# Rescheduling the adjacency-mask production on the Vector engine and the layer-0 aggregate split against the attention score tiles on the Scalar and Vector engines

A Trainium2 kernel in raw Bass, reviewed for correctness before it was run.

## The reference

~~~python
import numpy as np
import jax
import jax.numpy as jnp
def _softmax(x, axis=-1):
    return jax.nn.softmax(x, axis=axis)
def _gelu(x):
    return jax.nn.gelu(x, approximate=True)
def _silu(x):
    return jax.nn.silu(x)
def _sigmoid(x):
    return jax.nn.sigmoid(x)
def _layernorm(x, axis=-1, eps=1e-05):
    m = jnp.mean(x, axis=axis, keepdims=True)
    v = jnp.var(x, axis=axis, keepdims=True)
    return (x - m) / jnp.sqrt(v + eps)
def _scatter_add(tgt, idx, src, axis=0):
    return tgt.at[idx].add(src)
def _segment_sum(src, seg, n):
    return jax.ops.segment_sum(src, seg, n)
kernel_name = 'mk_adj_resnorm_d2_adj_r2_d4aa5c'
def setup_inputs(seed: int=0):
    np.random.seed(seed)
    _w = jnp.asarray
    def _rec_inputs():
        import jax
        import jax.numpy as jnp
        _gk = jax.random.key(seed)
        x = -0.0002928 + 1 * jax.random.normal(jax.random.fold_in(_gk, 1), (16, 512, 128), jnp.float32)
        _a = jax.random.bernoulli(jax.random.fold_in(_gk, 2), 0.015625, (16, 512, 512))
        adj = _a.astype(jnp.int32)
        return (x, adj)
    x, adj = _rec_inputs()
    def _L0_gnn_setup():
        import jax, jax.numpy as jnp
        import numpy as np
        OUT = 128
        NUM_LAYERS = 3
        def _gru_cell(inp, h, w_ih, w_hh, b_ih, b_hh):
            gi = inp @ w_ih.T + b_ih
            gh = h @ w_hh.T + b_hh
            i_r, i_z, i_n = jnp.split(gi, 3, axis=-1)
            h_r, h_z, h_n = jnp.split(gh, 3, axis=-1)
            r = jax.nn.sigmoid(i_r + h_r)
            z = jax.nn.sigmoid(i_z + h_z)
            n = jnp.tanh(i_n + r * h_n)
            return (1.0 - z) * n + z * h
        key = jax.random.key(seed)
        ks = jax.random.split(key, 8)
        B, N, D = (32, 256, 128)
        x = jax.random.normal(ks[0], (B, N, D), dtype=jnp.float32)
        adj = jax.random.randint(ks[1], (B, N, N), 0, 2, dtype=jnp.int32)
        s = 1.0 / np.sqrt(OUT)
        weight = jax.random.uniform(ks[2], (NUM_LAYERS, OUT, OUT), jnp.float32, -s, s)
        w_ih = jax.random.uniform(ks[3], (3 * OUT, OUT), jnp.float32, -s, s)
        w_hh = jax.random.uniform(ks[4], (3 * OUT, OUT), jnp.float32, -s, s)
        b_ih = jax.random.uniform(ks[5], (3 * OUT,), jnp.float32, -s, s)
        b_hh = jax.random.uniform(ks[6], (3 * OUT,), jnp.float32, -s, s)
        return {'x': x, 'adj': adj, 'weight': weight, 'w_ih': w_ih, 'w_hh': w_hh, 'b_ih': b_ih, 'b_hh': b_hh}
    _L0_gnn_all = _L0_gnn_setup()
    _L0_gnn_in = {k: v for k, v in _L0_gnn_all.items() if k in ('weight', 'w_ih', 'w_hh', 'b_ih', 'b_hh')}
    del _L0_gnn_all
    def _L1_gnn_setup():
        import jax, jax.numpy as jnp
        import numpy as np
        B, N, F_IN, F_OUT = (8, 1024, 128, 128)
        ALPHA = 0.2
        NEG_BIG = -9000000000000000.0
        key = jax.random.key(seed)
        k1, k2, k3, k4 = jax.random.split(key, 4)
        x = jax.random.normal(k1, (B, N, F_IN), dtype=jnp.float32)
        adj = jax.random.randint(k2, (B, N, N), 0, 2, dtype=jnp.int32)
        gain = 1.414
        lim_W = gain * np.sqrt(6.0 / (F_IN + F_OUT))
        W = jax.random.uniform(k3, (F_IN, F_OUT), dtype=jnp.float32, minval=-lim_W, maxval=lim_W)
        lim_a = gain * np.sqrt(6.0 / (2 * F_OUT + 1))
        a = jax.random.uniform(k4, (2 * F_OUT, 1), dtype=jnp.float32, minval=-lim_a, maxval=lim_a)
        return {'x': x, 'adj': adj, 'W': W, 'a': a}
    _L1_gnn_all = _L1_gnn_setup()
    _L1_gnn_in = {k: v for k, v in _L1_gnn_all.items() if k in ('W', 'a')}
    del _L1_gnn_all
    return {'x': x, 'adj': adj, 'L0_gnn_weight': _L0_gnn_in['weight'], 'L0_gnn_w_ih': _L0_gnn_in['w_ih'], 'L0_gnn_w_hh': _L0_gnn_in['w_hh'], 'L0_gnn_b_ih': _L0_gnn_in['b_ih'], 'L0_gnn_b_hh': _L0_gnn_in['b_hh'], 'L1_gnn_W': _L1_gnn_in['W'], 'L1_gnn_a': _L1_gnn_in['a']}
def reference(x, adj, L0_gnn_weight, L0_gnn_w_ih, L0_gnn_w_hh, L0_gnn_b_ih, L0_gnn_b_hh, L1_gnn_W, L1_gnn_a):
    import jax
    import jax.numpy as jnp
    def _L0_gnn_ref(x, adj, weight, w_ih, w_hh, b_ih, b_hh):
        import jax, jax.numpy as jnp
        import numpy as np
        OUT = 128
        NUM_LAYERS = 3
        def _gru_cell(inp, h, w_ih, w_hh, b_ih, b_hh):
            gi = inp @ w_ih.T + b_ih
            gh = h @ w_hh.T + b_hh
            i_r, i_z, i_n = jnp.split(gi, 3, axis=-1)
            h_r, h_z, h_n = jnp.split(gh, 3, axis=-1)
            r = jax.nn.sigmoid(i_r + h_r)
            z = jax.nn.sigmoid(i_z + h_z)
            n = jnp.tanh(i_n + r * h_n)
            return (1.0 - z) * n + z * h
        A = (adj != 0).astype(x.dtype)
        h = x
        L = weight.shape[0]
        for i in range(L):
            m = jnp.einsum('bnd,de->bne', h, weight[i])
            aggr = jnp.einsum('bst,bsd->btd', A, m)
            h = _gru_cell(aggr, h, w_ih, w_hh, b_ih, b_hh)
        return h
    def _L1_gnn_ref(x, adj, W, a):
        import jax, jax.numpy as jnp
        import numpy as np
        B, N, F_IN, F_OUT = (8, 1024, 128, 128)
        ALPHA = 0.2
        NEG_BIG = -9000000000000000.0
        h = jnp.einsum('bnf,fo->bno', x, W)
        a1 = a[:F_OUT, 0]
        a2 = a[F_OUT:, 0]
        s1 = h @ a1
        s2 = h @ a2
        e = jax.nn.leaky_relu(s1[:, :, None] + s2[:, None, :], negative_slope=ALPHA)
        att = jnp.where(adj > 0, e, jnp.float32(NEG_BIG))
        att = jax.nn.softmax(att, axis=1)
        h_prime = jnp.einsum('bij,bjo->bio', att, h)
        return jax.nn.elu(h_prime)
    x = _layernorm(x + _L0_gnn_ref(x, adj, L0_gnn_weight, L0_gnn_w_ih, L0_gnn_w_hh, L0_gnn_b_ih, L0_gnn_b_hh), axis=-1)
    x = _layernorm(x + _L1_gnn_ref(x, adj, L1_gnn_W, L1_gnn_a), axis=-1)
    return x
_drawn_inputs = setup_inputs
def setup_inputs(seed=0):
    import zlib
    import numpy as np
    out = dict(_drawn_inputs(seed))
    spreads = {}
    factors = {}
    for name, (base, spread) in spreads.items():
        noise = np.random.default_rng([zlib.crc32(name.encode()), seed]).standard_normal(out[name].shape)
        drawn = base * np.exp(spread * noise) if base else spread * noise
        out[name] = jnp.asarray(drawn.astype(out[name].dtype))
    for name, factor in factors.items():
        out[name] = (out[name] * factor).astype(out[name].dtype)
    return out
~~~

## The kernel before

This version passed the check below.

~~~python
from contextlib import ExitStack
import concourse.bass as bass
from concourse import mybir
def gnn_gat_kernel(nc, x, adj, weight, w_ih, w_hh, b_ih, b_hh, gat_w, gat_a, out):
    f32, f32r, bf16, i32 = mybir.dt.float32, mybir.dt.float32r, mybir.dt.bfloat16, mybir.dt.int32
    ALU, ACT = mybir.AluOpType, mybir.ActivationFunctionType
    B, N, D = x.shape
    P = 128
    NT = N // P
    LAYERS = weight.shape[0]
    GATES = 3
    RING = 5
    LAG = LAYERS
    BIG = float(2 ** 53)
    ALPHA = 0.2
    EPS = 1e-5
    def is_int(t):
        return not isinstance(t, bass.RuntimeValue)
    def has_layer(t, k):
        return not is_int(t) or 0 <= t - k < B
    def has_gat(t):
        return not is_int(t) or 0 <= t - LAG < B
    def had_gat(t):
        return not is_int(t) or has_gat(t - 1)
    def has_nat(t, k):
        return not is_int(t) or 1 <= t <= B
    def slot(t, k):
        q = LAYERS * t - LAYERS + (LAYERS - 1 - k)
        if is_int(t):
            q += (1 if t == 0 else 0) - (1 if t == B + 1 else 0)
        return q
    def turn(t, k):
        return 2 * t - 2 + k
    def split_count(t, k):
        return 2 * t + (1 - k)
    x_t = x.rearrange("b (s p) d -> b p s d", p=P)
    adj_t = adj.rearrange("b (s p) n -> b p s n", p=P)
    out_t = out.rearrange("b (s p) d -> b p s d", p=P)
    ctx = ExitStack()
    with ctx:
        def sb(name, shape, dt=f32):
            return ctx.enter_context(nc.sbuf_tensor(name, shape, dt))
        def sem(name):
            return ctx.enter_context(nc.semaphore(name))
        ident = sb("ident", [P, P])
        ident_r = sb("ident_r", [P, P], f32r)
        mask_eye = sb("mask_eye", [P, P], bf16)
        w_nat = sb("w_nat", [P, LAYERS, D])
        wih_nat = sb("wih_nat", [P, GATES, D])
        whh_nat = sb("whh_nat", [P, GATES, D])
        rows = sb("rows", [8, P])
        cols = sb("cols", [P, 8])
        w_T = sb("w_T", [P, LAYERS, D])
        wih_T = sb("wih_T", [P, GATES * D])
        gatw = sb("gatw", [P, D])
        gatw_T = sb("gatw_T", [P, D])
        a_wide = sb("a_wide", [P, 2, P])
        whh_hi = sb("whh_hi", [P, GATES * D], f32r)
        whh_lo = sb("whh_lo", [P, GATES * D], f32r)
        wc_hi = sb("wc_hi", [P, LAYERS, GATES * D], f32r)
        wc_lo = sb("wc_lo", [P, LAYERS, GATES * D], f32r)
        wa1_hi = sb("wa1_hi", [P, P], f32r)
        wa1_lo = sb("wa1_lo", [P, P], f32r)
        wa2x4 = sb("wa2x4", [P, D])
        half_b = sb("half_b", [P, GATES])
        tick = sb("tick", [P, 8])
        eps = sb("eps", [P, NT])
        minus_half = sb("minus_half", [P, NT])
        x_nat = sb("x_nat", [P, NT, D])
        x_res = sb("x_res", [P, NT, D])
        adj_in = sb("adj_in", [P, NT, N], i32)
        edge = sb("edge", [P, RING, NT, N], f32r)
        off = sb("off", [P, RING, NT, N], bf16)
        hT = sb("hT", [P, LAYERS + 1, N])
        hT_hi = sb("hT_hi", [P, LAYERS, N], f32r)
        hT_lo = sb("hT_lo", [P, LAYERS, N], f32r)
        h_nat = sb("h_nat", [P, LAYERS, 2, NT * D], f32r)
        agg_hi = sb("agg_hi", [P, N], f32r)
        agg_lo = sb("agg_lo", [P, N], f32r)
        hn = sb("hn", [P, N])
        tr = sb("tr", [P, N])
        tz = sb("tz", [P, N])
        t1 = sb("t1", [P, N])
        t2 = sb("t2", [P, N])
        nn = sb("nn", [P, N])
        dd = sb("dd", [P, N])
        ee = sb("ee", [P, N])
        y1 = sb("y1", [P, NT, D])
        y2 = sb("y2", [P, NT, D])
        stats = sb("stats", [P, 2, NT, 6])
        mv = sb("mv", [P, 2, NT, 2])
        var_eps = sb("var_eps", [P, 2, NT])
        rstd = sb("rstd", [P, 2, NT])
        x1 = sb("x1", [P, NT, D])
        x1T_hi = sb("x1T_hi", [P, N], f32r)
        x1T_lo = sb("x1T_lo", [P, N], f32r)
        s2_junk = sb("s2_junk", [P, NT, D])
        s2x4 = sb("s2x4", [P, NT])
        relu4 = sb("relu4", [P, 2, N])
        neg_e = sb("neg_e", [P, 2, N])
        neg_max = sb("neg_max", [P, NT])
        prob = sb("prob", [P, NT, N])
        col_sum = sb("col_sum", [P, NT])
        inv_sum = sb("inv_sum", [P, NT])
        x1_div = sb("x1_div", [P, NT, D])
        yT = sb("yT", [P, N])
        elu_q = sb("elu_q", [P, NT * D])
        elu_e = sb("elu_e", [P, NT * D])
        res = sb("res", [P, NT * D])
        out_nat = sb("out_nat", [P, NT, D])
        def bank(name, n=512, dt=f32):
            return ctx.enter_context(nc.psum_tensor(name, [P, n], dt))
        p_agg = bank("p_agg")
        p_hn = bank("p_hn")
        p_r = bank("p_r")
        p_z = bank("p_z")
        p_in = bank("p_in")
        p_turn = bank("p_turn", 2 * N, f32r)
        p_gat = bank("p_gat")
        p_xT = p_turn[:, 0:N].bitcast(f32)
        p_odd = p_turn[:, N:2 * N].bitcast(f32)
        p_score = [p_gat[:, :], p_odd]
        const_in = sem("const_in")
        made_ident = sem("made_ident")
        made_const = sem("made_const")
        const_turned = sem("const_turned")
        const_kept = sem("const_kept")
        const_mul = sem("const_mul")
        const_hi = sem("const_hi")
        const_lo = sem("const_lo")
        x_in = sem("x_in")
        x_res_in = sem("x_res_in")
        adj_loaded = sem("adj_loaded")
        edge_made = sem("edge_made")
        off_made = sem("off_made")
        x_hi_made = sem("x_hi_made")
        x_lo_made = sem("x_lo_made")
        xT_turned = sem("xT_turned")
        xT_kept = sem("xT_kept")
        xT_hi_made = sem("xT_hi_made")
        xT_lo_made = sem("xT_lo_made")
        agg_done = sem("agg_done")
        agg_hi_made = sem("agg_hi_made")
        agg_lo_made = sem("agg_lo_made")
        hn_done = sem("hn_done")
        hn_kept = sem("hn_kept")
        r_done = sem("r_done")
        in_done = sem("in_done")
        z_done = sem("z_done")
        r_tanh = sem("r_tanh")
        z_tanh = sem("z_tanh")
        t1_made = sem("t1_made")
        t2_made = sem("t2_made")
        n_tanh = sem("n_tanh")
        d_made = sem("d_made")
        e_made = sem("e_made")
        h_made = sem("h_made")
        h_hi_made = sem("h_hi_made")
        h_lo_made = sem("h_lo_made")
        nat_turned = sem("nat_turned")
        nat_kept = sem("nat_kept")
        h3_turned = sem("h3_turned")
        y1_made = sem("y1_made")
        y2_made = sem("y2_made")
        stats_made = [sem(f"stats_made{n}") for n in range(2)]
        var_made = [sem(f"var_made{n}") for n in range(2)]
        eps_added = [sem(f"eps_added{n}") for n in range(2)]
        rstd_made = [sem(f"rstd_made{n}") for n in range(2)]
        x1_made = sem("x1_made")
        x1T_turned = sem("x1T_turned")
        x1T_hi_made = sem("x1T_hi_made")
        x1T_lo_made = sem("x1T_lo_made")
        s2_made = sem("s2_made")
        score_done = sem("score_done")
        relu_done = sem("relu_done")
        nege_made = sem("nege_made")
        exp_done = sem("exp_done")
        inv_made = sem("inv_made")
        div_made = sem("div_made")
        att_done = sem("att_done")
        yT_kept = sem("yT_kept")
        gat_done = sem("gat_done")
        q_made = sem("q_made")
        elu_exp = sem("elu_exp")
        res_made = sem("res_made")
        out_made = sem("out_made")
        stored = sem("stored")
        block = ctx.enter_context(nc.Block())
        def run(eng, iteration):
            for t in range(LAG + 1):
                iteration(t)
            with eng.Fori(LAG + 1, B) as t:
                iteration(t)
            for t in range(B, B + LAG + 1):
                iteration(t)
        @block.sync
        def _(sp):
            def load_adj(b):
                sp.dma_start(adj_in[:, :, :], adj_t[b]).then_inc(adj_loaded, 16)
            sp.dma_start(x_nat[:, :, :], x_t[0]).then_inc(x_in, 16)
            load_adj(0)
            loads = [(w_nat[:, :, :], weight.rearrange("l d e -> d l e")),
                     (wih_nat[:, :, :], w_ih.rearrange("(g p) e -> p g e", p=P)),
                     (whh_nat[:, :, :], w_hh.rearrange("(g p) e -> p g e", p=P)),
                     (rows[0:3, :], b_ih.rearrange("(g p) -> g p", p=P)),
                     (rows[3:6, :], b_hh.rearrange("(g p) -> g p", p=P)),
                     (rows[6:8, :], gat_a.rearrange("(g p) o -> g (p o)", p=P)),
                     (gatw[:, :], gat_w)]
            for dst, src in loads:
                sp.dma_start(dst, src).then_inc(const_in, 16)
            def store(b):
                sp.wait_ge(out_made, b + 1)
                sp.dma_start(out_t[b], out_nat[:, :, :]).then_inc(stored, 16)
            def iteration(t):
                if has_layer(t + 1, 0):
                    sp.wait_ge(xT_turned, t + 1)
                    sp.wait_ge(x_lo_made, t + 1)
                    sp.dma_start(x_nat[:, :, :], x_t[t + 1]).then_inc(x_in, 16)
                    sp.wait_ge(edge_made, t + 1)
                    sp.wait_ge(off_made, t + 1)
                    load_adj(t + 1)
                if has_gat(t + 1):
                    if not is_int(t) or t - LAG >= 0:
                        sp.wait_ge(y1_made, t - LAG + 1)
                    sp.dma_start(x_res[:, :, :], x_t[t + 1 - LAG]).then_inc(x_res_in, 16)
                if not is_int(t) or t - LAG >= 1:
                    store(t - LAG - 1)
            for t in range(LAG + 1):
                iteration(t)
            with sp.Fori(LAG + 1, B - 1) as t:
                iteration(t)
            for t in range(B - 1, B + LAG):
                iteration(t)
            store(B - 1)
            sp.wait_ge(stored, 16 * B)
        @block.gpsimd
        def _(pool):
            nc.gpsimd.memset(ident[:, :], 0.0).then_inc(made_ident, 1)
            nc.gpsimd.memset(mask_eye[:, :], 0.0).then_inc(made_ident, 1)
            pool.wait_ge(made_ident, 2)
            for m, v in ((ident, 1.0), (mask_eye, -BIG)):
                nc.gpsimd.affine_select(out=m[:, :], in_=m[:, :], compare_op=ALU.not_equal, fill=v, base=0,
                                        pattern=[[-1, P]], channel_multiplier=1).then_inc(made_ident, 1)
            nc.gpsimd.memset(minus_half[:, :], -0.5).then_inc(made_ident, 1)
            nc.gpsimd.memset(eps[:, :], EPS).then_inc(made_ident, 1)
            pool.wait_ge(made_ident, 6)
            def root(which, count):
                nc.gpsimd.tensor_tensor(var_eps[:, which, :], mv[:, which, :, 1], eps[:, :], ALU.add)\
                    .then_inc(eps_added[which], 1)
                pool.wait_ge(eps_added[which], count)
                return nc.gpsimd.tensor_tensor(rstd[:, which, :], var_eps[:, which, :], minus_half[:, :], ALU.pow)
            def iteration(t):
                b = t - LAG
                if has_gat(t):
                    pool.wait_ge(var_made[0], b + 1)
                    root(0, b + 1).then_inc(rstd_made[0], 1)
                if had_gat(t):
                    pool.wait_ge(var_made[1], b)
                    root(1, b).then_inc(rstd_made[1], 1)
            iteration(LAG)
            with pool.Fori(LAG + 1, B + LAG) as t:
                iteration(t)
            iteration(B + LAG)
        @block.tensor
        def _(pe):
            def split_product(dst, w_hi, w_lo, r_hi, r_lo, start, stop):
                nc.tensor.matmul(dst, w_lo, r_hi, start=start, stop=False)
                nc.tensor.matmul(dst, w_hi, r_lo, start=False, stop=False)
                return nc.tensor.matmul(dst, w_hi, r_hi, start=False, stop=stop)
            pe.wait_ge(made_ident, 5)
            pe.wait_ge(const_in, 16 * 7)
            for k in range(LAYERS):
                nc.tensor.transpose(p_agg[:, k * P:(k + 1) * P], w_nat[:, k, :], ident[:, :])
            nc.tensor.transpose(p_agg[:, 3 * P:4 * P], gatw[:, :], ident[:, :]).then_inc(const_turned, 1)
            for g in range(GATES):
                nc.tensor.transpose(p_hn[:, g * P:(g + 1) * P], wih_nat[:, g, :], ident[:, :])
            nc.tensor.transpose(p_hn[:, 3 * P:3 * P + 8], rows[:, :], ident[0:8, 0:8]).then_inc(const_turned, 1)
            for g in range(GATES):
                last = nc.tensor.transpose(p_r[:, g * P:(g + 1) * P], whh_nat[:, g, :], ident[:, :])
            last.then_inc(const_turned, 1)
            pe.wait_ge(const_kept, 6)
            for k, dst in enumerate((p_z, p_in, p_gat)):
                nc.tensor.matmul(dst[:, 0:GATES * D], w_T[:, k, :], wih_T[:, :], start=True, stop=True)\
                    .then_inc(const_mul, 1)
            nc.tensor.matmul(p_xT[:, 0:P], gatw_T[:, :], a_wide[:, 0, :], start=True, stop=True)\
                .then_inc(const_mul, 1)
            nc.tensor.matmul(p_odd[:, 0:D], a_wide[:, 1, :], gatw_T[:, :], start=True, stop=True)\
                .then_inc(const_mul, 1)
            pe.wait_ge(const_hi, 6)
            pe.wait_ge(const_lo, 5)
            def layer(t, k, between=None):
                q, b = slot(t, k), t - k
                later = not (is_int(t) and q == 0)
                if k == 0:
                    pe.wait_ge(x_hi_made, b + 1)
                    pe.wait_ge(x_lo_made, b + 1)
                    pe.wait_ge(edge_made, b + 1)
                else:
                    pe.wait_ge(nat_kept, turn(t if k == 1 else t - 1, k - 1) + 1)
                if later:
                    pe.wait_ge(agg_lo_made, q)
                for s in range(NT):
                    for part in (1, 0):
                        last = nc.tensor.matmul(p_agg[:, :], h_nat[:, k, part, s * D:(s + 1) * D],
                                                edge[:, b % RING, s, :],
                                                start=(s == 0 and part == 1), stop=(s == NT - 1 and part == 0))
                last.then_inc(agg_done, 1)
                if k == 0:
                    pe.wait_ge(xT_hi_made, b + 1)
                    pe.wait_ge(xT_lo_made, b + 1)
                h = (hT_hi[:, k, :], hT_lo[:, k, :])
                def w(hi, lo, g):
                    return hi[:, g * D:(g + 1) * D], lo[:, g * D:(g + 1) * D]
                if later:
                    pe.wait_ge(hn_kept, q)
                split_product(p_hn[:, :], *w(whh_hi, whh_lo, 2), *h, True, True).then_inc(hn_done, 1)
                if later:
                    pe.wait_ge(r_tanh, q)
                split_product(p_r[:, :], *w(whh_hi, whh_lo, 0), *h, True, False)
                if later:
                    pe.wait_ge(z_tanh, q)
                split_product(p_z[:, :], *w(whh_hi, whh_lo, 1), *h, True, False)
                if between:
                    between()
                pe.wait_ge(agg_hi_made, q + 1)
                pe.wait_ge(agg_lo_made, q + 1)
                a = (agg_hi[:, :], agg_lo[:, :])
                wc = (wc_hi[:, k, :], wc_lo[:, k, :])
                split_product(p_r[:, :], *w(*wc, 0), *a, False, True).then_inc(r_done, 1)
                if later:
                    pe.wait_ge(t2_made, q)
                if k == LAYERS - 1 and had_gat(t):
                    pe.wait_ge(res_made, t - LAG)
                split_product(p_in[:, :], *w(*wc, 2), *a, True, True).then_inc(in_done, 1)
                split_product(p_z[:, :], *w(*wc, 1), *a, False, True).then_inc(z_done, 1)
            def to_nat(t, k):
                src = t - 1 if k == 0 else t
                pe.wait_ge(h_hi_made, split_count(src, k))
                pe.wait_ge(h_lo_made, split_count(src, k))
                if k == 0:
                    if not is_int(t) or t >= 2:
                        pe.wait_ge(nat_kept, turn(t - 1, 1) + 1)
                    else:
                        pe.wait_ge(xT_lo_made, t)
                else:
                    if has_layer(t, 0):
                        pe.wait_ge(xT_lo_made, t + 1)
                    pe.wait_ge(nat_kept, turn(t, 0) + 1)
                    if has_gat(t):
                        pe.wait_ge(nege_made, NT * (t - LAG) + NT)
                for part, src_T in ((0, hT_hi), (1, hT_lo)):
                    for s in range(NT):
                        last = nc.tensor.transpose(p_turn[:, part * N + s * P:part * N + (s + 1) * P],
                                                   src_T[:, k + 1, s * P:(s + 1) * P], ident_r[:, :])
                last.then_inc(nat_turned, 1)
            def scores(t, tiles):
                b = t - LAG
                if tiles[0] == 0:
                    pe.wait_ge(x1T_hi_made, b + 1)
                    pe.wait_ge(x1T_lo_made, b + 1)
                    if has_nat(t, 0):
                        pe.wait_ge(nat_kept, turn(t, 0) + 1)
                for j in tiles:
                    if j >= 2:
                        pe.wait_ge(nege_made, NT * b + j - 1)
                    dst = p_score[j % 2]
                    split_product(dst, wa1_hi[:, :], wa1_lo[:, :], x1T_hi[:, :], x1T_lo[:, :], True, False)
                    for s in range(NT):
                        last = nc.tensor.matmul(dst[:, s * P:(s + 1) * P],
                                                off[:, b % RING, s, j * P:(j + 1) * P], mask_eye[:, :],
                                                start=False, stop=(s == NT - 1))
                    last.then_inc(score_done, 1)
            def iteration(t):
                b = t - LAG
                if has_gat(t):
                    pe.wait_ge(h_made, slot(t - 1, 2) + 1)
                    if not is_int(t) or b > 0:
                        pe.wait_ge(yT_kept, b)
                    for s in range(NT):
                        last = nc.tensor.transpose(p_gat[:, s * P:(s + 1) * P], hT[:, LAYERS, s * P:(s + 1) * P],
                                                   ident[:, :])
                    last.then_inc(h3_turned, 1)
                if has_layer(t, 2):
                    layer(t, 2, (lambda: to_nat(t, 0)) if has_nat(t, 0) else None)
                elif has_nat(t, 0):
                    to_nat(t, 0)
                if has_gat(t):
                    pe.wait_ge(x1_made, b + 1)
                    for s in range(NT):
                        last = nc.tensor.transpose(p_gat[:, s * P:(s + 1) * P], x1[:, s, :], ident[:, :])
                    last.then_inc(x1T_turned, 1)
                if has_layer(t, 1):
                    layer(t, 1, (lambda: scores(t, (0, 1))) if has_gat(t) else None)
                elif has_gat(t):
                    scores(t, (0, 1))
                if has_layer(t, 0):
                    pe.wait_ge(x_in, 16 * (t + 1))
                    if has_nat(t, 0):
                        pe.wait_ge(nat_kept, turn(t, 0) + 1)
                    for s in range(NT):
                        last = nc.tensor.transpose(p_xT[:, s * P:(s + 1) * P], x_nat[:, s, :], ident[:, :])
                    last.then_inc(xT_turned, 1)
                if has_gat(t):
                    scores(t, (2, 3))
                if has_layer(t, 0):
                    layer(t, 0)
                if has_gat(t):
                    pe.wait_ge(div_made, b + 1)
                    pe.wait_ge(exp_done, NT * b + NT)
                    for j in range(NT):
                        last = nc.tensor.matmul(p_gat[:, :], x1_div[:, j, :], prob[:, j, :],
                                                start=(j == 0), stop=(j == NT - 1))
                    last.then_inc(att_done, 1)
                if has_nat(t, 1):
                    to_nat(t, 1)
                if has_gat(t):
                    pe.wait_ge(yT_kept, b + 1)
                    if has_layer(t, 0):
                        pe.wait_ge(t2_made, slot(t, 0) + 1)
                    for s in range(NT):
                        last = nc.tensor.matmul(p_in[:, s * D:(s + 1) * D], yT[:, s * P:(s + 1) * P], gatw[:, :],
                                                start=True, stop=True)
                    last.then_inc(gat_done, 1)
            run(pe, iteration)
        @block.scalar
        def _(act):
            act.wait_ge(const_turned, 1)
            nc.scalar.activation(w_T[:, :, :], p_agg[:, 0:3 * P].rearrange("p (l d) -> p l d", l=LAYERS),
                                 ACT.Identity).then_inc(const_kept, 1)
            nc.scalar.activation(gatw_T[:, :], p_agg[:, 3 * P:4 * P], ACT.Identity).then_inc(const_kept, 1)
            act.wait_ge(const_turned, 2)
            nc.scalar.activation(wih_T[:, :], p_hn[:, 0:GATES * D], ACT.Identity).then_inc(const_kept, 1)
            nc.scalar.activation(cols[:, :], p_hn[:, 3 * P:3 * P + 8], ACT.Identity).then_inc(const_kept, 1)
            act.wait_ge(const_turned, 3)
            nc.scalar.activation(whh_hi[:, :], p_r[:, 0:GATES * D], ACT.Identity).then_inc(const_hi, 1)
            for k, src in enumerate((p_z, p_in, p_gat)):
                act.wait_ge(const_mul, k + 1)
                nc.scalar.activation(wc_hi[:, k, :], src[:, 0:GATES * D], ACT.Identity).then_inc(const_hi, 1)
            act.wait_ge(const_mul, 4)
            nc.scalar.activation(wa1_hi[:, :], p_xT[:, 0:P], ACT.Identity).then_inc(const_hi, 1)
            act.wait_ge(const_mul, 5)
            nc.scalar.activation(wa2x4[:, :], p_odd[:, 0:D], ACT.Identity, scale=4.0).then_inc(const_hi, 1)
            act.wait_ge(made_const, 3)
            act.wait_ge(const_kept, 6)
            def agg_part(t, k):
                act.wait_ge(agg_done, slot(t, k) + 1)
                nc.scalar.activation(agg_hi[:, :], p_agg[:, :], ACT.Identity).then_inc(agg_hi_made, 1)
            def gate_hn(t, k):
                q = slot(t, k)
                act.wait_ge(hn_done, q + 1)
                if not (is_int(t) and q == 0):
                    act.wait_ge(t1_made, q)
                nc.scalar.activation(hn[:, :], p_hn[:, :], ACT.Identity, bias=half_b[:, 2:3], scale=0.5)\
                    .then_inc(hn_kept, 1)
            def gate_r(t, k):
                act.wait_ge(r_done, slot(t, k) + 1)
                nc.scalar.activation(tr[:, :], p_r[:, :], ACT.Tanh, bias=half_b[:, 0:1], scale=0.5)\
                    .then_inc(r_tanh, 1)
            def gate_z(t, k):
                q = slot(t, k)
                act.wait_ge(z_done, q + 1)
                if not (is_int(t) and q == 0):
                    act.wait_ge(e_made, q)
                nc.scalar.activation(tz[:, :], p_z[:, :], ACT.Tanh, bias=half_b[:, 1:2], scale=0.5)\
                    .then_inc(z_tanh, 1)
            def gate_n(t, k):
                q = slot(t, k)
                act.wait_ge(t2_made, q + 1)
                if not (is_int(t) and q == 0):
                    act.wait_ge(h_made, q)
                nc.scalar.activation(nn[:, :], t2[:, :], ACT.Tanh, bias=cols[:, 2:3]).then_inc(n_tanh, 1)
            def split_h(t, k):
                act.wait_ge(h_made, slot(t, k) + 1)
                nc.scalar.activation(hT_hi[:, k + 1, :], hT[:, k + 1, :], ACT.Identity).then_inc(h_hi_made, 1)
            def keep_nat(t, k):
                act.wait_ge(nat_turned, turn(t, k) + 1)
                nc.scalar.activation(h_nat[:, k + 1, :, :],
                                     p_turn[:, :].bitcast(f32).rearrange("p (h n) -> p h n", h=2), ACT.Identity)\
                    .then_inc(nat_kept, 1)
            def relu_tile(b, j):
                act.wait_ge(score_done, NT * b + j + 1)
                if j >= 2:
                    act.wait_ge(nege_made, NT * b + j - 1)
                nc.scalar.activation(relu4[:, j % 2, :], p_score[j % 2], ACT.Relu,
                                     bias=s2x4[:, j:j + 1], scale=4.0).then_inc(relu_done, 1)
            def exp_tile(b, j):
                act.wait_ge(nege_made, NT * b + j + 1)
                nc.scalar.activation(prob[:, j, :], neg_e[:, j % 2, :], ACT.Exp, bias=neg_max[:, j:j + 1],
                                     scale=-1.0, accum_out=col_sum[:, j:j + 1]).then_inc(exp_done, 1)
            def elu(b):
                act.wait_ge(gat_done, b + 1)
                nc.scalar.activation(elu_q[:, :], p_in[:, :], ACT.Relu, scale=-1.0).then_inc(q_made, 1)
                act.wait_ge(q_made, b + 1)
                nc.scalar.activation(elu_e[:, :], elu_q[:, :], ACT.Exp, scale=-1.0).then_inc(elu_exp, 1)
            def iteration(t):
                b = t - LAG
                if had_gat(t):
                    elu(b - 1)
                if has_layer(t, 2):
                    agg_part(t, 2)
                    gate_hn(t, 2)
                    gate_r(t, 2)
                if has_nat(t, 0):
                    keep_nat(t, 0)
                if has_layer(t, 2):
                    gate_z(t, 2)
                if has_gat(t):
                    act.wait_ge(x1T_turned, b + 1)
                    nc.scalar.activation(x1T_hi[:, :], p_gat[:, :], ACT.Identity).then_inc(x1T_hi_made, 1)
                if has_layer(t, 2):
                    gate_n(t, 2)
                if has_layer(t, 1):
                    agg_part(t, 1)
                    gate_hn(t, 1)
                if has_layer(t, 0):
                    act.wait_ge(x_in, 16 * (t + 1))
                    if not is_int(t) or t >= 1:
                        act.wait_ge(agg_done, slot(t - 1, 0) + 1)
                    nc.scalar.activation(h_nat[:, 0, 0, :].rearrange("p (s d) -> p s d", s=NT), x_nat[:, :, :],
                                         ACT.Identity).then_inc(x_hi_made, 1)
                if has_gat(t):
                    act.wait_ge(s2_made, b + 1)
                    relu_tile(b, 0)
                    relu_tile(b, 1)
                if has_layer(t, 1):
                    gate_r(t, 1)
                if has_gat(t):
                    exp_tile(b, 0)
                if has_layer(t, 1):
                    gate_z(t, 1)
                if has_gat(t):
                    exp_tile(b, 1)
                if has_layer(t, 1):
                    gate_n(t, 1)
                if has_layer(t, 0):
                    act.wait_ge(xT_turned, t + 1)
                    if not is_int(t) or t >= 1:
                        act.wait_ge(d_made, slot(t - 1, 0) + 1)
                    nc.scalar.activation(hT_hi[:, 0, :], p_xT, ACT.Identity).then_inc(xT_hi_made, 1)
                if has_gat(t):
                    relu_tile(b, 2)
                if has_layer(t, 0):
                    act.wait_ge(xT_lo_made, t + 1)
                    nc.scalar.activation(hT[:, 0, :], p_xT, ACT.Identity).then_inc(xT_kept, 1)
                if has_gat(t):
                    relu_tile(b, 3)
                if has_layer(t, 0):
                    agg_part(t, 0)
                if has_gat(t):
                    exp_tile(b, 2)
                if has_layer(t, 0):
                    gate_hn(t, 0)
                if has_gat(t):
                    exp_tile(b, 3)
                if has_layer(t, 1):
                    split_h(t, 1)
                if has_layer(t, 0):
                    gate_r(t, 0)
                    gate_z(t, 0)
                    gate_n(t, 0)
                if has_gat(t):
                    act.wait_ge(att_done, b + 1)
                    nc.scalar.activation(yT[:, :], p_gat[:, :], ACT.Identity).then_inc(yT_kept, 1)
                if has_nat(t, 1):
                    keep_nat(t, 1)
                if has_layer(t, 0):
                    split_h(t, 0)
            run(act, iteration)
        @block.vector
        def _(dve):
            dve.wait_ge(made_ident, 5)
            nc.vector.tensor_copy(ident_r[:, :], ident[:, :]).then_inc(made_const, 1)
            dve.wait_ge(const_kept, 4)
            for g in range(2):
                nc.vector.tensor_copy(a_wide[:, g, :], cols[:, 6 + g:7 + g].broadcast_to([P, P]))\
                    .then_inc(const_kept, 1)
            nc.vector.tensor_tensor(t1[:, 0:2], cols[:, 0:2], cols[:, 3:5], ALU.add).then_inc(made_const, 1)
            nc.vector.tensor_scalar(half_b[:, 2:3], cols[:, 5:6], 0.5, None, ALU.mult)
            dve.wait_ge(made_const, 2)
            nc.vector.tensor_scalar(half_b[:, 0:2], t1[:, 0:2], 0.5, None, ALU.mult).then_inc(made_const, 1)
            dve.wait_ge(const_hi, 1)
            nc.vector.tensor_tensor(whh_lo[:, :], p_r[:, 0:GATES * D], whh_hi[:, :].bitcast(f32), ALU.subtract)\
                .then_inc(const_lo, 1)
            for k, src in enumerate((p_z, p_in, p_gat)):
                dve.wait_ge(const_hi, k + 2)
                nc.vector.tensor_tensor(wc_lo[:, k, :], src[:, 0:GATES * D], wc_hi[:, k, :].bitcast(f32),
                                        ALU.subtract).then_inc(const_lo, 1)
            dve.wait_ge(const_hi, 5)
            nc.vector.tensor_tensor(wa1_lo[:, :], p_xT[:, 0:P], wa1_hi[:, :].bitcast(f32), ALU.subtract)\
                .then_inc(const_lo, 1)
            dve.wait_ge(const_hi, 6)
            def agg_part(t, k):
                q = slot(t, k)
                dve.wait_ge(agg_hi_made, q + 1)
                nc.vector.tensor_tensor(agg_lo[:, :], p_agg[:, :], agg_hi[:, :].bitcast(f32), ALU.subtract)\
                    .then_inc(agg_lo_made, 1)
            def make_t1(t, k):
                q = slot(t, k)
                dve.wait_ge(hn_kept, q + 1)
                dve.wait_ge(r_tanh, q + 1)
                nc.vector.scalar_tensor_tensor(t1[:, :], tr[:, :], 1.0, hn[:, :], ALU.add, ALU.mult)\
                    .then_inc(t1_made, 1)
            def make_t2(t, k):
                q = slot(t, k)
                dve.wait_ge(t1_made, q + 1)
                dve.wait_ge(in_done, q + 1)
                if not (is_int(t) and q == 0):
                    dve.wait_ge(n_tanh, q)
                nc.vector.tensor_tensor(t2[:, :], p_in[:, :], t1[:, :], ALU.add).then_inc(t2_made, 1)
            def make_d(t, k):
                q = slot(t, k)
                dve.wait_ge(n_tanh, q + 1)
                if k == 0:
                    dve.wait_ge(xT_kept, t + 1)
                nc.vector.tensor_tensor(dd[:, :], hT[:, k, :], nn[:, :], ALU.subtract).then_inc(d_made, 1)
            def make_e(t, k):
                q = slot(t, k)
                dve.wait_ge(d_made, q + 1)
                dve.wait_ge(z_tanh, q + 1)
                nc.vector.scalar_tensor_tensor(ee[:, :], tz[:, :], 1.0, dd[:, :], ALU.add, ALU.mult)\
                    .then_inc(e_made, 1)
            def make_h(t, k):
                q = slot(t, k)
                dve.wait_ge(e_made, q + 1)
                nc.vector.scalar_tensor_tensor(hT[:, k + 1, :], ee[:, :], 0.5, nn[:, :], ALU.mult, ALU.add)\
                    .then_inc(h_made, 1)
            def split_h(t, k):
                dve.wait_ge(h_hi_made, split_count(t, k))
                nc.vector.tensor_tensor(hT_lo[:, k + 1, :], hT[:, k + 1, :], hT_hi[:, k + 1, :].bitcast(f32),
                                        ALU.subtract).then_inc(h_lo_made, 1)
            def after_wait(n):
                nc.vector.memset(tick[:, n:n + 1], 0.0)
            def node_stats(which, src):
                for s in range(NT):
                    last = nc.vector.bn_stats(stats[:, which, s, :], src[:, s, :])
                last.then_inc(stats_made[which], 1)
            def moments(which, b):
                dve.wait_ge(stats_made[which], b + 1)
                after_wait(which)
                for s in range(NT):
                    last = nc.vector.bn_aggr(mv[:, which, s, :], stats[:, which, s, :])
                last.then_inc(var_made[which], 1)
            def normalize(which, dst, src, tiles):
                for s in tiles:
                    last = nc.vector.tensor_scalar(dst[:, s, :], src[:, s, :], mv[:, which, s, 0:1],
                                                   rstd[:, which, s:s + 1], ALU.subtract, ALU.mult)
                return last
            def neg_e_tile(b, j):
                dve.wait_ge(relu_done, NT * b + j + 1)
                if j >= 2:
                    dve.wait_ge(exp_done, NT * b + j - 1)
                after_wait(2 + j)
                nc.vector.tensor_tensor_reduce(neg_e[:, j % 2, :], p_score[j % 2], relu4[:, j % 2, :],
                                               -ALPHA, 3e38, ALU.add, ALU.min, neg_max[:, j:j + 1])\
                    .then_inc(nege_made, 1)
            def iteration(t):
                b = t - LAG
                if has_layer(t, 0):
                    dve.wait_ge(adj_loaded, 16 * (t + 1))
                    nc.vector.tensor_scalar(edge[:, t % RING, :, :], adj_in[:, :, :], 0.0, None, ALU.not_equal)\
                        .then_inc(edge_made, 1)
                if has_gat(t):
                    dve.wait_ge(h3_turned, b + 1)
                    dve.wait_ge(x_res_in, 16 * (b + 1))
                    nc.vector.tensor_tensor(y1[:, :, :], p_gat[:, :].rearrange("p (s d) -> p s d", s=NT),
                                            x_res[:, :, :], ALU.add).then_inc(y1_made, 1)
                if had_gat(t):
                    dve.wait_ge(q_made, b)
                    nc.vector.scalar_tensor_tensor(res[:, :], p_in[:, :], 0.0,
                                                   x1[:, :, :].rearrange("p s d -> p (s d)"),
                                                   ALU.max, ALU.add).then_inc(res_made, 1)
                if has_gat(t):
                    dve.wait_ge(y1_made, b + 1)
                    node_stats(0, y1)
                if has_layer(t, 2):
                    agg_part(t, 2)
                if has_gat(t):
                    moments(0, b)
                if had_gat(t):
                    dve.wait_ge(elu_exp, b)
                    dve.wait_ge(res_made, b)
                    nc.vector.scalar_tensor_tensor(y2[:, :, :].rearrange("p s d -> p (s d)"), elu_e[:, :], -1.0,
                                                   res[:, :], ALU.add, ALU.add).then_inc(y2_made, 1)
                if had_gat(t):
                    dve.wait_ge(y2_made, b)
                    node_stats(1, y2)
                if has_gat(t):
                    dve.wait_ge(rstd_made[0], b + 1)
                    if had_gat(t):
                        dve.wait_ge(res_made, b)
                    normalize(0, x1, y1, range(NT)).then_inc(x1_made, 1)
                if has_layer(t, 2):
                    make_t1(t, 2)
                if has_layer(t, 2):
                    make_t2(t, 2)
                if has_gat(t):
                    dve.wait_ge(x1_made, b + 1)
                    for s in range(NT):
                        last = nc.vector.tensor_tensor_reduce(s2_junk[:, s, :], x1[:, s, :], wa2x4[:, :], 1.0, 0.0,
                                                              ALU.mult, ALU.add, s2x4[:, s:s + 1])
                    last.then_inc(s2_made, 1)
                if has_gat(t):
                    dve.wait_ge(x1T_hi_made, b + 1)
                    nc.vector.tensor_tensor(x1T_lo[:, :], p_gat[:, :], x1T_hi[:, :].bitcast(f32), ALU.subtract)\
                        .then_inc(x1T_lo_made, 1)
                if has_layer(t, 2):
                    make_d(t, 2)
                if has_layer(t, 1):
                    agg_part(t, 1)
                if has_layer(t, 2):
                    make_e(t, 2)
                if had_gat(t):
                    moments(1, b - 1)
                if has_layer(t, 2):
                    make_h(t, 2)
                if has_layer(t, 0):
                    dve.wait_ge(x_hi_made, t + 1)
                    nc.vector.tensor_tensor(h_nat[:, 0, 1, :].rearrange("p (s d) -> p s d", s=NT), x_nat[:, :, :],
                                            h_nat[:, 0, 0, :].bitcast(f32).rearrange("p (s d) -> p s d", s=NT),
                                            ALU.subtract).then_inc(x_lo_made, 1)
                if has_gat(t):
                    neg_e_tile(b, 0)
                if has_layer(t, 1):
                    make_t1(t, 1)
                if has_gat(t):
                    neg_e_tile(b, 1)
                if has_layer(t, 1):
                    make_t2(t, 1)
                if has_layer(t, 0):
                    nc.vector.tensor_scalar(off[:, t % RING, :, :], adj_in[:, :, :], 0.0, None, ALU.is_le)\
                        .then_inc(off_made, 1)
                if has_layer(t, 0):
                    dve.wait_ge(xT_hi_made, t + 1)
                    nc.vector.tensor_tensor(hT_lo[:, 0, :], p_xT, hT_hi[:, 0, :].bitcast(f32), ALU.subtract)\
                        .then_inc(xT_lo_made, 1)
                if has_layer(t, 1):
                    make_d(t, 1)
                if has_gat(t):
                    neg_e_tile(b, 2)
                if has_layer(t, 0):
                    agg_part(t, 0)
                if has_layer(t, 1):
                    make_e(t, 1)
                if has_gat(t):
                    neg_e_tile(b, 3)
                if has_layer(t, 1):
                    make_h(t, 1)
                if has_gat(t):
                    dve.wait_ge(exp_done, NT * b + NT)
                    nc.vector.reciprocal(inv_sum[:, :], col_sum[:, :]).then_inc(inv_made, 1)
                    dve.wait_ge(inv_made, b + 1)
                    nc.vector.tensor_tensor(x1_div[:, :, :], x1[:, :, :],
                                            inv_sum[:, :].rearrange("p (s o) -> p s o", o=1).broadcast_to([P, NT, D]),
                                            ALU.mult).then_inc(div_made, 1)
                if has_layer(t, 1):
                    split_h(t, 1)
                if has_layer(t, 0):
                    make_t1(t, 0)
                    make_t2(t, 0)
                if had_gat(t):
                    dve.wait_ge(rstd_made[1], b)
                    if not is_int(b) or b >= 2:
                        dve.wait_ge(stored, 16 * (b - 1))
                    normalize(1, out_nat, y2, (0, 1, 2))
                if has_layer(t, 0):
                    make_d(t, 0)
                    make_e(t, 0)
                if had_gat(t):
                    normalize(1, out_nat, y2, (3,)).then_inc(out_made, 1)
                if has_layer(t, 0):
                    make_h(t, 0)
                    split_h(t, 0)
            run(dve, iteration)
_INS = ["x", "adj", "L0_gnn_weight", "L0_gnn_w_ih", "L0_gnn_w_hh", "L0_gnn_b_ih", "L0_gnn_b_hh", "L1_gnn_W",
        "L1_gnn_a"]
def kernel(**inputs):
    import numpy as _np
    import concourse.bacc as _bacc
    from concourse import mybir as _mybir
    from concourse.bass_utils import run_bass_kernel_spmd as _run
    nc = _bacc.Bacc("TRN2", target_bir_lowering=False, num_devices=1)
    arrays, args = {}, []
    for name in _INS:
        a = _np.ascontiguousarray(inputs[name])
        arrays[f"in_{name}"] = a
        args.append(nc.dram_tensor(f"in_{name}", a.shape, _mybir.dt.from_np(a.dtype), kind="ExternalInput").ap())
    shape = arrays["in_x"].shape
    args.append(nc.dram_tensor("out_0", shape, _mybir.dt.float32, kind="ExternalOutput").ap())
    gnn_gat_kernel(nc, *args)
    r = _run(nc, [arrays], core_ids=[0])
    return r.results[0]["out_0"]
~~~

## The change

The kernel pipelines three GRU graph layers and one attention layer over 16 batches, with each engine running its own program under hand-written semaphores. This version makes the 0/1 edge mask of batch t+1 at the end of Vector trip t, through a new helper `make_edge`, so that the next trip starts directly on the residual and layer-2 work. It also takes the layer-0 aggregate split ahead of the fourth score tile on the Scalar engine, and finishes that score tile on the Vector engine before the layer-1 state update. The Vector loop is re-cut so that its dynamic part ends one trip earlier and the last mask is never requested past batch 15.

~~~diff
--- before.py
+++ after.py
@@ -541,12 +541,12 @@
                     relu_tile(b, 2)
                 if has_layer(t, 0):
                     act.wait_ge(xT_lo_made, t + 1)
                     nc.scalar.activation(hT[:, 0, :], p_xT, ACT.Identity).then_inc(xT_kept, 1)
+                if has_layer(t, 0):
+                    agg_part(t, 0)
                 if has_gat(t):
                     relu_tile(b, 3)
-                if has_layer(t, 0):
-                    agg_part(t, 0)
                 if has_gat(t):
                     exp_tile(b, 2)
                 if has_layer(t, 0):
                     gate_hn(t, 0)
@@ -644,8 +644,12 @@
                 for s in tiles:
                     last = nc.vector.tensor_scalar(dst[:, s, :], src[:, s, :], mv[:, which, s, 0:1],
                                                    rstd[:, which, s:s + 1], ALU.subtract, ALU.mult)
                 return last
+            def make_edge(b):
+                dve.wait_ge(adj_loaded, 16 * (b + 1))
+                nc.vector.tensor_scalar(edge[:, b % RING, :, :], adj_in[:, :, :], 0.0, None, ALU.not_equal)\
+                    .then_inc(edge_made, 1)
             def neg_e_tile(b, j):
                 dve.wait_ge(relu_done, NT * b + j + 1)
                 if j >= 2:
                     dve.wait_ge(exp_done, NT * b + j - 1)
@@ -654,12 +658,8 @@
                                                -ALPHA, 3e38, ALU.add, ALU.min, neg_max[:, j:j + 1])\
                     .then_inc(nege_made, 1)
             def iteration(t):
                 b = t - LAG
-                if has_layer(t, 0):
-                    dve.wait_ge(adj_loaded, 16 * (t + 1))
-                    nc.vector.tensor_scalar(edge[:, t % RING, :, :], adj_in[:, :, :], 0.0, None, ALU.not_equal)\
-                        .then_inc(edge_made, 1)
                 if has_gat(t):
                     dve.wait_ge(h3_turned, b + 1)
                     dve.wait_ge(x_res_in, 16 * (b + 1))
                     nc.vector.tensor_tensor(y1[:, :, :], p_gat[:, :].rearrange("p (s d) -> p s d", s=NT),
@@ -738,13 +738,12 @@
                 if has_gat(t):
                     neg_e_tile(b, 2)
                 if has_layer(t, 0):
                     agg_part(t, 0)
+                if has_gat(t):
+                    neg_e_tile(b, 3)
                 if has_layer(t, 1):
                     make_e(t, 1)
-                if has_gat(t):
-                    neg_e_tile(b, 3)
-                if has_layer(t, 1):
                     make_h(t, 1)
                 if has_gat(t):
                     dve.wait_ge(exp_done, NT * b + NT)
                     nc.vector.reciprocal(inv_sum[:, :], col_sum[:, :]).then_inc(inv_made, 1)
@@ -768,10 +767,19 @@
                 if had_gat(t):
                     normalize(1, out_nat, y2, (3,)).then_inc(out_made, 1)
                 if has_layer(t, 0):
                     make_h(t, 0)
+                if not is_int(t) or t + 1 < B:
+                    make_edge(t + 1)
+                if has_layer(t, 0):
                     split_h(t, 0)
-            run(dve, iteration)
+            make_edge(0)
+            for t in range(LAG + 1):
+                iteration(t)
+            with dve.Fori(LAG + 1, B - 1) as t:
+                iteration(t)
+            for t in range(B - 1, B + LAG + 1):
+                iteration(t)
 _INS = ["x", "adj", "L0_gnn_weight", "L0_gnn_w_ih", "L0_gnn_w_hh", "L0_gnn_b_ih", "L0_gnn_b_hh", "L1_gnn_W",
         "L1_gnn_a"]
 def kernel(**inputs):
     import numpy as _np
~~~

## The check

The check is the build for the chip, then a run in the instruction-level simulator with its race detector on. The run must end, and the outputs must be finite and agree with the reference within bounds. The ways it can end:

A. it passes
B. a data race: two accesses to the same memory (SBUF, PSUM or DRAM) that nothing orders, a PSUM bank conflict among them
C. a semaphore race: a wait that different increments can meet, or an increment or clear that is not ordered with a wait and can change what the wait sees
D. deadlock or hang: instructions wait on each other for ever, whether the build finds the cycle, the simulator stops, or the run times out
E. NaN or inf turns up in an output or on the way
F. wrong values: finite, but they differ from the reference by more than the check allows
G. a read of memory that was never written or still holds another tile's data, or an access out of bounds
H. the build refuses the kernel: no space, an operand or instruction that the hardware rules do not allow, or a check of the builder such as low-precision accumulation
I. the chip stops the program with an error

## The review, before the run

Constants: B=16, NT=4, LAG=3, RING=5.

**adj_in (least trusted).** SP writes it. The Vector engine reads it twice, now in different trips: `make_edge(t)` at the end of trip t-1 and `off` in the middle of trip t.
- SP trip t issues `load_adj(t + 1)` only after `sp.wait_ge(edge_made, t + 1)` and `sp.wait_ge(off_made, t + 1)`, so both readers of batch t have finished.
- `off` has no wait of its own, but `make_edge(t)` already waited for `adj_loaded` at 16(t+1) on the same engine. The next load cannot start before `off_made` reaches t+1.
- Only one load is in flight at a time, so a wait on `adj_loaded` cannot be met by parts of two transfers.

**Deadlock around make_edge(t+1).** It waits for `adj_loaded` at 16(t+2).
- SP trip t needs `xT_turned` t+1, `x_lo_made` t+1, `edge_made` t+1 and `off_made` t+1. The Vector part of these comes earlier in trip t or in trip t-1. The PE transposes precede `layer(t, 0)`, whose results the Vector engine has already used.
- SP's store in trip t-1 waits for `out_made` = t-4, which is issued before `make_edge(t)`. SP trip t's own store comes after its load.
- Nothing SP needs lies behind `split_h(t, 0)`, so there is no cycle.

**Trip counts.** `make_edge(0)` runs first, trips 0–3 make 1–4, `dve.Fori(LAG + 1, B - 1)` runs 4–14 and makes 5–15, and `t + 1 < B` stops trip 15. That is 16 increments against 16 loads. Trips 15–19 are static. `slot` has no correction at t=15, so its counts match the PE and Scalar loops, which still run trip 15 dynamically.

**edge ring.** Batch t+1 takes the slot of batch t-4, last read by `layer(t-2, 2)`. The Vector engine learned of that read through `agg_done`, `agg_hi_made` and its own `agg_part(t-2, 2)`. The mask for t=4 overwrites batch 0, read in trip 2. Live batches t-2..t+1 use four of five slots. PE still waits for `edge_made` b+1 before layer 0.

**Scalar reorder.** `agg_part(t, 0)` now precedes `relu_tile(b, 3)`.
- It needs `agg_done`, which PE posts after `scores(t, (2, 3))`. For j=3 those scores wait for `nege_made` 4b+2, met by tile 1.
- PE's layer-0 aggregate needs `agg_lo_made` 3t-1, from the layer-1 split, and nothing from relu tile 3. The Scalar engine cannot block itself.
- `agg_hi` is reused safely: `agg_done` for layer 0 follows layer 1's products on PE. The Trainium skill's TensorE page says matmuls finish in program order.

**Vector reorder.** The order is now neg_e 2, aggregate split, neg_e 3, `make_e`, `make_h`.
- neg_e 3 needs `relu_done` 4b+4, which the Scalar engine posts after `agg_part`, and `exp_done` 4b+2, posted earlier.
- Scalar `exp_tile(b, 2)` needs 4b+3, posted before the Vector aggregate split. `exp_tile(b, 3)` needs neg_e 3. `split_h(t, 1)` needs `make_h(t, 1)`, which follows with its inputs ready.
- `gate_z(t, 0)` still waits for `e_made`. `ee` keeps its same-engine order.

**PSUM.** `p_agg` passes PE, Scalar, Vector, PE under three semaphores. `p_odd` passes PE, relu, neg_e, then `to_nat(t, 1)`, which waits for `nege_made` 4b+4. `p_xT` is kept before `split_h(t, 1)` on the Scalar engine, which `to_nat` awaits. The reorder opens no new overlap on a bank.

**relu4, neg_e, s2x4, neg_max.** Two-deep reuse is held by `nege_made` 4b+j-1 and `exp_done` 4b+j-1. Rewrites in the next trip follow `relu_done` 4b+4 and `exp_done` 4b+4.

**Edge trips.** At t=0 the mask is ready before PE's first wait on `edge_made`. At t=16–18 no layer 0 exists, so the score tiles run in plain order.

**Build and numerics.** `(t + 1) % RING` is the same kind of index as PE's `(t - k) % RING`. No shape, dtype or arithmetic changes.

A 93%, B 2%, C 1%, D 2%, E 0.3%, F 0.5%, G 0.4%, H 0.6%, I 0.2%.

Forecast: A.

## The result

The version passed the check.

## Which parts matter

Each of these was run through the same check:

- the change without its part at lines 545 to 548 (from `if has_gat(t):`) of the kernel before: passed the check
- the change without its part at lines 658 to 661 (from `if has_layer(t, 0):`) of the kernel before: failed with a data race ("RaceCondition: Single-core race (core 0) / WRITE(edge) without proper synchronization with prior op WRITE(edge) which is DVE instruction #12, but this WRITE is only synchronized with DVE instructions through #4. / Prior Instruction I-1870 : DVE TensorScalarPtr wait:S[adj_loaded]>=16 out=[dt.float32r@edge_set:[[10240, 128], [1, 2048]]] in=[dt.int32@adj_in_set:[[2048, 128], [1, 2048]], 0] op0=AluOpType.not_equal reverse0=False op1=AluOpType.bypass reverse1=False apply_transpose=False is_tensor_scalar_addr=False is_scalar_tensor_tensor=False is_tensor_tenso")

## Why

**The handshake on adj_in.** The buffer has one slot. The load of batch t+1 is issued in Sync trip t, after `sp.wait_ge(edge_made, t + 1)` and `sp.wait_ge(off_made, t + 1)`, so both readers of batch t have finished. The `off` write no longer has an `adj_loaded` wait ahead of it in its own trip. It relies on `dve.wait_ge(adj_loaded, 16 * (b + 1))` in `make_edge(t)`, which the Vector engine has already passed at the end of trip t-1, or before the loop for batch 0. No later load can land before `off_made` reaches t+1.

**No cycle at the new wait.** In Vector code order, trip t posts `x_lo_made` t+1, then `off_made` t+1, and only later reaches `make_edge(t + 1)`, which waits for 16(t+2). Sync's load in trip t needs just those counts, `edge_made` t+1 from the previous Vector trip, and `xT_turned` t+1. Sync trip t-1 ends with a store that needs `out_made` t-4, posted in Vector trip t-1 ahead of `make_edge(t)`. Had `make_edge(t + 1)` stood above the `off` write, the Vector engine would wait for a load that itself waits for `off_made` t+1: a deadlock (not run).

**The count at the end.** `make_edge(0)`, static trips 0–3 and dynamic trips 4–14 make 1 + 4 + 11 = 16 masks, against 16 loads. Trip 15 is static, so `t + 1 < B` stops it. With the old bound B, trip 15 would be dynamic, `not is_int(t)` would be true, and the engine would wait for 272 while 16 loads give 256: a hang (not run). `slot` makes no correction at t = 15, so the static trip counts as the dynamic one did.

**The edge ring.** `make_edge(t + 1)` takes the slot of batch t-4. Between the two writes, PE waits for `edge_made` and reads the slot in three layers. The last of them is `layer(t-2, 2)`, whose `agg_done` reaches the Vector engine through `agg_hi_made`. This orders the old write and its reads before the new write.

The second left-out run shows that such a chain is needed. With the old four lines kept, the first Vector trip writes slot 0 again straight after `make_edge(0)`. The tool names "DVE instruction #12" and says the new write "is only synchronized with DVE instructions through #4". Counted from one, eleven Vector instructions stand before `make_edge(0)`, so it is the twelfth. The fourth is the `t1[:, 0:2]` add, covered by `dve.wait_ge(made_const, 2)`. Program order on one engine did not satisfy the detector for two writes. Taking out the old block is therefore part of the move. Leaving it would also have doubled `edge_made`, but the run ended on the race.

**The Scalar reorder.** `agg_part(t, 0)` waits for PE's layer-0 aggregate, which follows `scores(t, (2, 3))`. Those scores need `nege_made` up to 4b+2, from tiles 0 and 1, and nothing from relu tile 3. On the Vector side the aggregate split stands before `neg_e_tile(b, 3)`, which needs relu tile 3, which Scalar now posts after its own aggregate part. No wait points backwards. The first left-out run passed with the old Scalar order, so both orders pass the check and this part is not needed for that.

**Not settled.** The earlier `neg_e_tile(b, 3)` and the re-cut loop were not left out on their own. No run shows whether the new order is faster.

## On a chip

A simulator pass leaves timing and real completion order open; no chip run is shown. The Trainium skill's VectorE page reports that a Vector read straight after a Vector write can be stale on trn2 without a semaphore, and the rescheduled chains that were traced carry one, so by the code no new exposure was found.

## The review in hindsight

The forecast was right. Three steps decided it: the `adj_in` handshake worked through with counts, the tally of 16 masks against 16 loads with trip 15 made static, and the ring argument that carried PE's read back to the Vector engine through `agg_done` and `agg_hi_made`. The left-out run confirms that such a chain matters.

One line rests on too little: "`ee` keeps its same-engine order." The detector rejected two `edge` writes that had only same-engine order. The next `make_e` is in fact ordered after the previous `make_h` by semaphores: `act.wait_ge(h_made, q)` in `gate_n`, then `n_tanh`, then `d_made`. Naming these would have closed the point.

"The mask for t=4 overwrites batch 0" is also loose: it is the mask of batch 5, made in trip 4.

## What to carry to other kernels

When a producer moves from the top of one loop trip to the end of the trip before, check that the old copy is gone, that a prologue call covers the first item, and that the dynamic loop ends before the item past the last. For each reused slot, find the semaphore path from the old write through its readers to the new write; the run with the old write left in shows that program order on one engine did not satisfy the race detector. Place the moved wait against everything its supplier needs, and check that whatever of it the waiting engine must post, directly or through another engine, stands earlier in that engine's code order.
